# A change to a kernel

A Trainium2 kernel in raw Bass. Each change is traced through the code before it is run; then its result is given, and at the end why.

## The inputs

From the reference program:

~~~python
kernel_name = 'mk_sandwich_d1_jaxref_r4_3d54b5'
_drawn_inputs = setup_inputs
def setup_inputs(seed: int=0):
    np.random.seed(seed)
    _w = jnp.asarray
    def _L0_attn_setup():
        import jax, jax.numpy as jnp
        import numpy as np
        D_M = 256
        D_K = 256
        D_V = 256
        key = jax.random.key(seed)
        k1, k2, k3 = jax.random.split(key, 3)
        t = jax.random.normal(k1, (4, 512, D_M), dtype=jnp.float32)
        W_qkv = jax.random.normal(k2, (2 * D_K + D_V, D_M), dtype=jnp.float32) * (1.0 / np.sqrt(D_M))
        b_qkv = jax.random.normal(k3, (2 * D_K + D_V,), dtype=jnp.float32) * 0.01
        return {'t': t, 'W_qkv': W_qkv, 'b_qkv': b_qkv}
    _L0_attn_in = _L0_attn_setup()
    def _L0_ffn_setup():
        import jax, jax.numpy as jnp
        import numpy as np
        DIM = 256
        HIDDEN = 768
        SCALE = 1.0 / 127.0
        def _dequant(w_int, dtype):
            return w_int.astype(dtype) * jnp.asarray(SCALE, dtype)
        key = jax.random.key(seed)
        k_x, k_g, k_u, k_d = jax.random.split(key, 4)
        x = jax.random.normal(k_x, (4, 512, DIM), dtype=jnp.float32)
        w_gate = jax.random.randint(k_g, (HIDDEN, DIM), -127, 128, dtype=jnp.int32)
        w_up = jax.random.randint(k_u, (HIDDEN, DIM), -127, 128, dtype=jnp.int32)
        w_down = jax.random.randint(k_d, (DIM, HIDDEN), -127, 128, dtype=jnp.int32)
        return {'x': x, 'w_gate': w_gate, 'w_up': w_up, 'w_down': w_down}
    _L0_ffn_in = _L0_ffn_setup()
    _d = {'L0_attn_t': _L0_attn_in['t'], 'L0_attn_W_qkv': _L0_attn_in['W_qkv'], 'L0_attn_b_qkv': _L0_attn_in['b_qkv'], 'L0_ffn_w_gate': _L0_ffn_in['w_gate'], 'L0_ffn_w_up': _L0_ffn_in['w_up'], 'L0_ffn_w_down': _L0_ffn_in['w_down']}
    _x0 = _d['L0_attn_t']
    _d['L0_attn_t'] = jax.random.normal(jax.random.fold_in(jax.random.key(seed), 1), (16, 1024, 256), dtype=_x0.dtype)
    del _x0
    return _d
def setup_inputs(seed=0):
    import zlib
    import numpy as np
    out = dict(_drawn_inputs(seed))
    spreads = {}
    factors = {}
    for name, (base, spread) in spreads.items():
        noise = np.random.default_rng([zlib.crc32(name.encode()), seed]).standard_normal(out[name].shape)
        drawn = base * np.exp(spread * noise) if base else spread * noise
        out[name] = jnp.asarray(drawn.astype(out[name].dtype))
    for name, factor in factors.items():
        out[name] = (out[name] * factor).astype(out[name].dtype)
    return out
~~~

## The kernel

This version passes the check below. Parts that the changes do not touch are left out, as marked.

~~~python
# ... lines 1 to 11 stand in the diff
        self.count = {}
    def put(self, engine, fn, waits=(), sig=None, step=1):
        got = None
        if sig is not None:
            self.count[sig] = self.count.get(sig, 0) + step
            got = (sig, self.count[sig])
        self.ops[engine].append((fn, [w for w in waits if w is not None], sig, step))
        return got
    def play(self, engine, handle, sems, part, seen, *args):
        for fn, waits, sig, step in part:
            for name, value in waits:
                if seen.get(name, 0) < value:
                    handle.wait_ge(sems[name], value)
                    seen[name] = value
            inst = fn(handle, *args)
            if sig is not None:
# ... lines 28 to 34 stand in the diff
    AX = mybir.AxisListType
    ctx = ExitStack()
    with ctx:
        def sb(name, shape, dt=f32):
            return ctx.enter_context(nc.sbuf_tensor(name, shape, dt))
# ... lines 40 to 63 stand in the diff
        bvb = sb("bvb", [128, D])
        one1 = sb("one1", [1, 128])
        ones = sb("ones", [128, 1])
        mhalf = sb("mhalf", [128, NT])
# ... lines 68 to 73 stand in the diff
        st4, mv4, rs4 = sb("st4", [128, 4, 6]), sb("mv4", [128, 4, 2]), sb("rs4", [128, 4])
        nmx = sb("nmx", [128, 4])
        rsum = sb("rsum", [128, 8])
        rinv = sb("rinv", [128, 8])
        SB = [pb("S0", [128, 1024]), pb("S1", [128, 1024])]
        TB = [pb("T0", [128, 512]), pb("T1", [128, 512])]
        OB = [pb("O0", [128, 512]), pb("O1", [128, 512])]
        q = Queues()
        put = q.put
        sfree = [(), ()]
        tfree = [(), ()]
        ofree = [(), ()]
        tturn = [0]
        def tbank():
# ... lines 88 to 104 stand in the diff
            terms = []
            for sh, sl, mh, ml in pairs:
                terms += [(sh, mh), (sh, ml), (sl, mh)]
            for i, (s, m) in enumerate(terms):
                last = pe.matmul(out, s, m, start=(start and i == 0), stop=(stop and i == len(terms) - 1))
            return last
        wq_s = X[1][:, 0:6, :]
        stage = [gs[:, 0:4, :], gs[:, 4:6, :], ft[:, :, :], hf[:, 0, :].rearrange("p (c d) -> p c d", d=D)]
        d_t = [yt[:, 0:3, :].rearrange("p a b -> p (a b)"), yn[:, 0:3, :].rearrange("p a b -> p (a b)")]
        l_w = put("act", lambda e: e.dma_start(wq_s, wqkv_d.rearrange("(c p) d -> p c d", p=128)), (), "d_wqkv", 16)
        l_b = put("act", lambda e: e.dma_start(b1[:, :], b_d.rearrange("(a n) -> a n", a=1)), (), "d_bias", 16)
        loads = {}
        def load_x(b, after=()):
            loads[b] = put("sp", lambda e: e.dma_start(X[b % 2][:, :, :], x_d[b, :, :].rearrange("(p t) d -> p t d", t=NT)),
                           after, f"d_x{b % 2}", 16)
        halves = [put("sp", lambda e, h=h: e.dma_start(
            X[0][:, 4 * h:4 * h + 4, :], x_d[0, :, :].rearrange("(p t) d -> p t d", t=NT)[:, 4 * h:4 * h + 4, :]), (), f"d_x0{'ab'[h]}", 16)
            for h in range(2)]
        for w, (dram, name) in enumerate(((wg_d, "d_g"), (wu_d, "d_u"))):
            for n, (c0, c1) in enumerate(((0, 4), (4, 6))):
                l = put("sp", lambda e, w=w, n=n, c0=c0, c1=c1, dram=dram: e.dma_start(
                    stage[2 * w + n].bitcast(i32), dram[c0 * 128:c1 * 128, :].rearrange("(c p) d -> p c d", p=128)), (), name, 16)
            if w == 0:
                l_g = l
        l_u = l
        for i in range(2):
            l_d = put("sp", lambda e, i=i: e.dma_start(d_t[i].bitcast(i32), wd_d[i * 128:(i + 1) * 128, :]), (), "d_d", 16)
        c_id = put("pool", lambda e: e.memset(ident[:, :], 0.0), (), "p_const")
        c_id = put("pool", lambda e: e.affine_select(out=ident[:, :], in_=ident[:, :], compare_op=ALU.not_equal,
                                                     fill=1.0, base=0, pattern=[[-1, 128]], channel_multiplier=1),
                   [c_id], "p_const")
        c_on = put("pool", lambda e: e.memset(ones[:, :], 1.0), (), "p_const")
        c_on = put("pool", lambda e: e.memset(one1[:, :], 1.0), (), "p_const")
        c_on = put("pool", lambda e: e.memset(mhalf[:, :], -0.5), (), "p_const")
        last = {}
        def norm_stats(srcs, st, mv, ts, waits, after):
            got = [put("dve", lambda e, s=s, t=t: e.bn_stats(st[:, t, :], s), w, "v_st") for s, t, w in zip(srcs, ts, waits)]
# ... lines 142 to 149 stand in the diff
            X_ = X[b % 2]
            for t0, t1 in parts:
# ... lines 152 to 158 stand in the diff
            X_ = X[b % 2]
            for t in range(NT):
                last[f"xn{t}"] = put("dve", lambda e, t=t: e.tensor_scalar(
                    xn[:, t, :], X_[:, t, :], scalar1=mv1[:, t, 0:1], scalar2=rs1[:, t:t + 1],
                    op0=ALU.subtract, op1=ALU.mult), [last[f"rs1_{t}"], last.get(f"xl{t}"), last.get("xT_pe")], "v_xn")
# ... lines 164 to 179 stand in the diff
                                                  start=True, stop=True), [l_b, c_on], "t_w")
        v0 = put("dve", lambda e: e.tensor_copy(bq[:, :], pb_[:, 0:2]), [m], "v_w")
        for dj in range(2):
# ... lines 183 to 196 stand in the diff
            else:
                k, ps, free = None, *bank
            n = len(blocks)
            m = put("pe", lambda e, **_: [
                e.transpose(ps[:, j * 128:(j + 1) * 128], blk, ident[:, :]) for j, blk in enumerate(blocks)][-1],
                    [*ready, *free], "t_tr")
# ... lines 203 to 209 stand in the diff
        V_ok = []
# ... lines 211 to 224 stand in the diff
                [xn[:, t + j, d * 128:(d + 1) * 128] for d in range(2) for j in range(2)],
                xTh[:, :, t * 128:(t + 2) * 128], xTl[:, :, t * 128:(t + 2) * 128],
                [last[f"xn{t + 1}"], c_id], [last.get("S")], bank)
        def zproj(b, g):
            for dj in range(2):
                k = tbank()
                m = put("pe", lambda e, k=k, dj=dj, **_: mm3(e, TB[k][:, :], [
# ... lines 232 to 240 stand in the diff
            k, col = i % 2, i * 128
            m = None
            for half in range(2):
                m = put("pe", lambda e, half=half, **_: mm3(e, SB[k][:, half * 512:(half + 1) * 512], [
                    (zTh[:, dj, col:col + 128], zTl[:, dj, col:col + 128],
                     xTh[:, dj, half * 512:(half + 1) * 512], xTl[:, dj, half * 512:(half + 1) * 512]) for dj in range(2)]),
# ... lines 247 to 260 stand in the diff
            last[f"exp{c}"] = e_
            last[f"e{i}"] = e_
        def ptrans(b, g, t):
            i = 4 * g + t
            pbuf = i % 3
            for half in range(2):
                m, ok = transposed([P[:, pbuf, (4 * half + j) * 128:(4 * half + j + 1) * 128] for j in range(4)],
                                   PTh[:, 4 * half:4 * half + 4, t * 128:(t + 1) * 128],
                                   PTl[:, 4 * half:4 * half + 4, t * 128:(t + 1) * 128],
                                   [last[f"e{i}"]], [last.get("PV"), last.get("DN")])
                last[f"PTok{half}"] = ok
            last[f"PT{pbuf}"] = m
        def pv(b, g, between=None):
            last[f"rinv{g}"] = put("dve", lambda e: e.reciprocal(rinv[:, 4 * g:4 * g + 4], rsum[:, 4 * g:4 * g + 4]),
                                   [last[f"e{4 * g + 3}"], last.get(f"Y{g}")], "v_rinv")
            for dh in range(2):
                for q0 in range(0, NT, 4):
                    if between:
                        between(2 * dh + q0 // 4)
                    m = put("pe", lambda e, dh=dh, q0=q0, **_: mm3(e, OB[dh][:, :], [
                        (xh[:, kt, dh * 128:(dh + 1) * 128], xl[:, kt, dh * 128:(dh + 1) * 128],
                         PTh[:, kt, :], PTl[:, kt, :]) for kt in range(q0, q0 + 4)], q0 == 0, q0 == 4),
                            [*last[f"PTok{q0 // 4}"], last["xhat"], *ofree[dh]], "t_PV")
                last[f"PVm{dh}"] = m
# ... lines 285 to 291 stand in the diff
            todo = []
            for t0 in ts[::2]:
                pair = []
                for t in (t0, t0 + 1):
                    if t == 3 and between:
                        between()
                    out, free, setfree = banks(t)
                    m = put("pe", lambda e, t=t, out=out, **_: mm3(e, out, [
                        (oTh[:, dh, t * 128:(t + 1) * 128], oTl[:, dh, t * 128:(t + 1) * 128],
                         Vh[:, dh, :], Vl[:, dh, :]) for dh in range(2)]),
                            [*last["oT"], *V_ok, *free], "t_Y")
                    pair.append((t, out))
                last["Yp"] = m
                todo.append((m, pair, setfree))
            last["Ytodo"] = todo
        def after_y(b, g):
            X_ = X[b % 2]
            for m, pair, setfree in last["Ytodo"]:
                ys = []
                for t, out in pair:
                    i = 4 * g + t
                    ys.append(put("dve", lambda e, t=t, i=i, out=out: e.scalar_tensor_tensor(
                        out=yt[:, t, :], in0=out, scalar=rinv[:, i:i + 1], in1=bvb[:, :], op0=ALU.mult, op1=ALU.add),
                            [m, last[f"rinv{g}"], last.get(f"yadd{t}"), last.get("wprep"), bias_ok], "v_y"))
                last[f"Y{g}"] = ys[-1]
                setfree(ys[-1])
# ... lines 318 to 324 stand in the diff
                n = put("dve", lambda e, t=t: e.tensor_scalar(
                    yt[:, t, :], yt[:, t, :], scalar1=mv2[:, t, 0:1], scalar2=rs2[:, t:t + 1],
                    op0=ALU.subtract, op1=ALU.mult), [r], "v_yn")
                last[f"yadd{t}"] = put("pool", lambda e, t=t, i=i: e.tensor_tensor(
                    out=X_[:, i, :], in0=X_[:, i, :], in1=yt[:, t, :], op=ALU.add),
                    [n, last["xnorm_of"][b]], "p_x2")
                if t == 1:
                    yield
            yield
            for t0 in (0, 2):
                ts = (t0, t0 + 1)
# ... lines 336 to 342 stand in the diff
                last[f"yn{t}"] = put("dve", lambda e, t=t, i=i: e.tensor_scalar(
                    yn[:, t, :], X_[:, i, :], scalar1=mv3[:, t, 0:1], scalar2=rs3[:, t:t + 1],
                    op0=ALU.subtract, op1=ALU.mult), [r, last.get(f"ynT{t}")], "v_yn2")
                if t == 1:
                    yield
        def ytrans(b, g, banks=(None, None)):
            for t in (1, 3):
                m, ok = transposed(
                    [yn[:, t - 1, 0:128], yn[:, t, 0:128], yn[:, t - 1, 128:256], yn[:, t, 128:256]],
                    yTh[:, :, (t - 1) * 128:(t + 1) * 128], yTl[:, :, (t - 1) * 128:(t + 1) * 128],
                    [last[f"yn{t}"]], [last.get("GU")], banks[t // 2])
                last[f"ynT{t}"] = last[f"ynT{t - 1}"] = m
            last["yT"] = ok
        def passes(e, out, terms, start=True, stop=True):
            for i, (s_, m_) in enumerate(terms):
                last_ = e.matmul(out, s_, m_, start=(start and i == 0), stop=(stop and i == len(terms) - 1))
            return last_
        def gate_up(b, g, c):
            k, r = c % 2, c % 3
            for n, (wh, wl) in enumerate(((Gh, Gl), (Uh, Ul))):
                cs = slice(c * 128, (c + 1) * 128)
                m = put("pe", lambda e, three, n=n, wh=wh, wl=wl: passes(
                    e, SB[k][:, n * 512:(n + 1) * 512],
                    [(wh[:, di, cs], yTh[:, di, :]) for di in range(2)] +
                    [(wl[:, di, cs], yTh[:, di, :]) for di in range(2) if three], stop=False),
                        [last["yT"][0], *sfree[k]], "t_GU")
                m = put("pe", lambda e, three, n=n, wh=wh: passes(
# ... lines 370 to 379 stand in the diff
            for d in ([c - 1] if c else []) + ([c] if c == NC - 1 else []):
                hsplit(g, d)
        def hsplit(g, c):
            r, p = c % 3, last[f"p{c}"]
# ... lines 384 to 390 stand in the diff
        def down(b, g, between=None, at_once=False):
            X_ = X[b % 2]
            done, outs = [], {}
            for t in range(4):
                if t == 3 and between:
                    between()
                k = t // 2
                out = OB[k][:, (t % 2) * 256:(t % 2) * 256 + 256]
                for c0, c1 in (((0, NC - 3), (NC - 3, NC - 2), (NC - 2, NC - 1), (NC - 1, NC)) if t == 0 else ((0, NC),)):
                    ts_ = slice(t * 128, (t + 1) * 128)
                    m = put("pe", lambda e, three, out=out, c0=c0, c1=c1, ts_=ts_: passes(
                        e, out, [(h_[:, c, ts_], w_[:, c, :]) for c in range(c0, c1)
                                 for h_, w_ in ((PTh, Wh), (PTl, Wh), *(((PTh, Wl),) if three else ()))],
                        c0 == 0, c1 == NC),
                            [*last[f"hT{c1 - 1}"], *ofree[k]], "t_DN")
                last["DN"] = m
                outs[t] = out
                if t % 2 == 0:
# ... lines 409 to 415 stand in the diff
            last["down"] = (b, g, done)
        def down_end(b, g, done, ts=range(4)):
            X_ = X[b % 2]
            final = len(ts) == 2
            for t in ts:
                i, k = 4 * g + t, t // 2
                m, r, out = done[t]
                n = put("dve", lambda e, t=t, out=out: e.tensor_scalar(
                    ft[:, t, :], out, scalar1=mv4[:, t, 0:1], scalar2=rs4[:, t:t + 1],
                    op0=ALU.subtract, op1=ALU.mult), [m, r, last.get(f"fadd{t}")], "v_f")
                last[f"fn{t}"] = n
                a = put("dve" if final else "pool", lambda e, t=t, i=i: e.tensor_tensor(
                    out=X_[:, i, :], in0=X_[:, i, :], in1=ft[:, t, :], op=ALU.add), [n], "v_out" if final else "p_out")
                last[f"fadd{t}"] = a
                if t % 2 == 1:
                    ofree[k] = (n,)
            i0, i1 = 4 * g + ts[0], 4 * g + ts[-1] + 1
            o = put("sp", lambda e: e.dma_start(out_d[b, :, :].rearrange("(p t) d -> p t d", t=NT)[:, i0:i1, :],
                                               X_[:, i0:i1, :]), [a], f"d_out{b % 2}", 16)
            last[f"out{b % 2}"] = o
        def t_banks():
            pair = {}
            def banks(t):
                if t % 2 == 0:
                    pair["k"] = tbank()
                    free = tfree[pair["k"]]
                else:
                    free = ()
                k = pair["k"]
                def setfree(y):
                    tfree[k] = (y,)
                return TB[k][:, (t % 2) * 256:(t % 2) * 256 + 256], free, setfree
            return banks
        def s_half(k, j):
            return SB[k][:, j * 512:(j + 1) * 512], sfree[k]
        def s_used(k, readers):
            sfree[k] = (*sfree[k], *readers)
        def s_banks(k):
            first, ys = sfree[k], []
            def banks(t):
                def setfree(y):
                    ys.append(y)
                    sfree[k] = tuple(ys)
                return SB[k][:, t * 256:(t + 1) * 256], first, setfree
            return banks
        for t in range(0, NT, 2):
            xtrans(0, t)
        zproj(0, 0)
        zproj(0, 1)
        def ffn_weights():
            cv = []
            for n in range(4):
                cv.append(put("dve", lambda e, n=n: e.tensor_copy(stage[n], stage[n].bitcast(i32)), [(l_g, l_u)[n // 2]], "v_w"))
# ... lines 469 to 489 stand in the diff
            last["fl"] = r
        def ffn_flag():
            k = tbank()
            m = put("pe", lambda e, k=k, **_: e.matmul(TB[k][0:1, 0:1], fl[:, 4:5], ones[:, 0:1], start=True, stop=True),
                    [last["fl"], c_on, *tfree[k]], "t_w")
            last["flag"] = put("dve", lambda e, k=k: e.tensor_copy(flag[0:1, 0:1], TB[k][0:1, 0:1]), [m], "v_w")
            tfree[k] = (last["flag"],)
        prep = ffn_weights()
        def step(side, n=1):
            for _ in range(n):
                next(side, None)
        for b in range(B):
            more = b + 1 < B
            scores(b, 0, 0)
            if b:
                down(b - 1, 1)
            expo(b, 0, 0)
            xsplit(b, (0, 1))
            if b == 0:
                value_weights()
                load_x(1, V_ok)
            for t in (1, 2, 3):
                scores(b, 0, t)
                ptrans(b, 0, t - 1)
                expo(b, 0, t)
                if t == 1 and b:
                    down_end(*last["down"])
                    if more:
                        load_x(b + 1, [last[f"out{(b + 1) % 2}"]])
                xsplit(b, (2 * t, 2 * t + 1))
            scores(b, 1, 0)
            ptrans(b, 0, 3)
            expo(b, 1, 0)
            scores(b, 1, 1)
            expo(b, 1, 1)
            if b:
                pv(b, 0)
            else:
                pv(b, 0, between=lambda n: step(prep, (1, 3, 3, 3)[n]))
                step(prep, 99)
            if more:
                stats1(b + 1)
                xnorm(b + 1)
            pv_out(b, 0)
            if b == 0:
                ffn_flag()
                n_prologue = len(q.ops["pe"])
            ptrans(b, 1, 0)
            scores(b, 1, 2)
            ptrans(b, 1, 1)
            expo(b, 1, 2)
            scores(b, 1, 3)
            ptrans(b, 1, 2)
            expo(b, 1, 3)
            ymm(b, 0, range(4), s_banks(0), between=lambda: ptrans(b, 1, 3))
            side = after_y(b, 0)
            if more:
                xtrans(b + 1, 0, s_half(1, 0))
                xtrans(b + 1, 2, s_half(1, 1))
                s_used(1, last["xT0"])
            step(side, 4)
            def read_first(n):
                if n == 2:
                    pv_out(b, 1, (0,))
                    step(side, 4)
            pv(b, 1, between=read_first)
            pv_out(b, 1, (1,))
            step(side, 99)
            if more:
                zproj(b + 1, 0)
            ytrans(b, 0, (s_half(0, 0), s_half(0, 1)))
            s_used(0, last["yT"])
            if more:
                xtrans(b + 1, 4, s_half(1, 0))
                xtrans(b + 1, 6, s_half(1, 1))
                s_used(1, last["xT1"])
            ymm(b, 1, range(4), t_banks())
            side = after_y(b, 1)
            step(side)
            for c, n in enumerate((1, 1, 1, 1, 1, 0)):
# ... lines 570 to 576 left out
            for c in range(NC):
# ... lines 578 to 584 left out
        def _(e):
# ... lines 586 to 589 left out
        def _(e):
            q.play("pool", e, sems, q.ops["pool"], {})
        @block.scalar
        def _(e):
            q.play("act", e, sems, q.ops["act"], {})
        @block.vector
        def _(e):
            q.play("dve", e, sems, q.ops["dve"], {})
        @block.tensor
        def _(e):
            def run(part, seen, three):
                for fn, waits, sig, step in part:
                    for name, value in waits:
                        if seen.get(name, 0) < value:
                            e.wait_ge(sems[name], value)
                            seen[name] = value
                    inst = fn(e, three=three)
                    if sig is not None:
                        inst.then_inc(sems[sig], step)
# ... lines 609 to 617 left out
def kernel(**inputs):
    import numpy as _np
    import concourse.bacc as _bacc
    from concourse import mybir as _mybir
    from concourse.bass_utils import run_bass_kernel_spmd as _run
    nc = _bacc.Bacc("TRN2", target_bir_lowering=False, num_devices=1)
    arrays, args = {}, []
    for name in _INS:
        a = _np.ascontiguousarray(inputs[name])
        arrays[f"in_{name}"] = a
        args.append(nc.dram_tensor(f"in_{name}", a.shape, _mybir.dt.from_np(a.dtype), kind="ExternalInput").ap())
    out = nc.dram_tensor("out_x", (B, N, D), _mybir.dt.float32, kind="ExternalOutput").ap()
# ... lines 630 to 632 left out
~~~

## The check

Each version is built for the chip and then run in the instruction-level simulator with its race detector on. The run must end, and the outputs must be finite and agree with the reference within bounds. A version can fail by a data race, a semaphore race, a deadlock, NaN or inf, wrong values, a read of memory that it has not written, or a refusal by the build. The simulator fills memory that was never written with NaN and refuses most reads of bytes that still belong to an earlier tile.

## Change 1, to the kernel above

~~~diff
--- before.py
+++ after.py
@@ -1,11 +1,16 @@
 import concourse.bass as bass
 from concourse import mybir
 from contextlib import ExitStack
+import math
 B, N, D, F = 16, 1024, 256, 768
 NT = N // 128
 NC = F // 128
 EPS = 1e-5
 SCALE = 1.0 / 127.0
+XS = 2.0 ** 11
+LNP = 15.0 * math.log(2.0)
+OS = 2.0 ** -25
+ZS = 2.0 ** -20
 class Queues:
     def __init__(self):
         self.ops = {e: [] for e in ("pe", "act", "dve", "pool", "sp")}
@@ -28,7 +33,7 @@
                 inst.then_inc(sems[sig], step)
 def sandwich(nc, x_d, wqkv_d, b_d, wg_d, wu_d, wd_d, out_d):
     f32 = mybir.dt.float32
-    f32r = mybir.dt.float32r
+    f16 = mybir.dt.float16
     i32 = mybir.dt.int32
     ALU = mybir.AluOpType
     ACT = mybir.ActivationFunctionType
@@ -40,24 +45,24 @@
         def pb(name, shape):
             return ctx.enter_context(nc.psum_tensor(name, shape, f32))
         X = [sb(f"X{i}", [128, NT, D]) for i in range(2)]
-        xh, xl = sb("xh", [128, NT, D], f32r), sb("xl", [128, NT, D], f32r)
-        xTh, xTl = sb("xTh", [128, 2, N], f32r), sb("xTl", [128, 2, N], f32r)
-        zTh, zTl = sb("zTh", [128, 2, N], f32r), sb("zTl", [128, 2, N], f32r)
+        xh, xl = sb("xh", [128, NT, D], f16), sb("xl", [128, NT, D], f16)
+        xTh, xTl = sb("xTh", [128, 2, N], f16), sb("xTl", [128, 2, N], f16)
+        zTh, zTl = sb("zTh", [128, 2, N], f16), sb("zTl", [128, 2, N], f16)
         P = sb("P", [128, 3, N])
-        PTh, PTl = sb("PTh", [128, NT, 512], f32r), sb("PTl", [128, NT, 512], f32r)
-        oTh, oTl = sb("oTh", [128, 2, 512], f32r), sb("oTl", [128, 2, 512], f32r)
-        yTh, yTl = sb("yTh", [128, 2, 512], f32r), sb("yTl", [128, 2, 512], f32r)
+        PTh, PTl = sb("PTh", [128, NT, 512], f16), sb("PTl", [128, NT, 512], f16)
+        oTh, oTl = sb("oTh", [128, 2, 512], f16), sb("oTl", [128, 2, 512], f16)
+        yTh, yTl = sb("yTh", [128, 2, 512], f16), sb("yTl", [128, 2, 512], f16)
         xn = sb("xn", [128, NT, D])
         yt = sb("yt", [128, 4, D])
         yn = sb("yn", [128, 4, D])
         hf = sb("hf", [128, 3, 512])
         gs = sb("gs", [128, NC, D])
         ft = sb("ft", [128, 4, D])
-        Ah, Al = sb("Ah", [128, 2, D], f32r), sb("Al", [128, 2, D], f32r)
-        Vh, Vl = sb("Vh", [128, 2, D], f32r), sb("Vl", [128, 2, D], f32r)
-        Gh, Gl = sb("Gh", [128, 2, F], f32r), sb("Gl", [128, 2, F], f32r)
-        Uh, Ul = sb("Uh", [128, 2, F], f32r), sb("Ul", [128, 2, F], f32r)
-        Wh, Wl = sb("Wh", [128, NC, D], f32r), sb("Wl", [128, NC, D], f32r)
+        Ah, Al = sb("Ah", [128, 2, D], f16), sb("Al", [128, 2, D], f16)
+        Vh, Vl = sb("Vh", [128, 2, D], f16), sb("Vl", [128, 2, D], f16)
+        Gh, Gl = sb("Gh", [128, 2, F], f16), sb("Gl", [128, 2, F], f16)
+        Uh, Ul = sb("Uh", [128, 2, F], f16), sb("Ul", [128, 2, F], f16)
+        Wh, Wl = sb("Wh", [128, NC, D], f16), sb("Wl", [128, NC, D], f16)
         cb = sb("cb", [128, 2])
         bq = sb("bq", [128, 2])
         b1 = sb("b1", [1, 3 * D])
@@ -68,6 +73,13 @@
         ident = sb("ident", [128, 128])
         fl = sb("fl", [128, 8])
         flag = sb("flag", [1, 1], i32)
+        am = sb("am", [128, 6])
+        ax = sb("ax", [1, 6])
+        pw = sb("pw", [1, 16])
+        sc1 = sb("sc1", [128, 6])
+        sc2 = sb("sc2", [128, 6])
+        zw = sb("zw", [128, 2, 512])
+        mxs = sb("mxs", [128, 4])
         st1, mv1, rs1 = sb("st1", [128, NT, 6]), sb("mv1", [128, NT, 2]), sb("rs1", [128, NT])
         st2, mv2, rs2 = sb("st2", [128, 4, 6]), sb("mv2", [128, 4, 2]), sb("rs2", [128, 4])
         st3, mv3, rs3 = sb("st3", [128, 4, 6]), sb("mv3", [128, 4, 2]), sb("rs3", [128, 4])
@@ -88,17 +100,15 @@
             i = tturn[0] % 2
             tturn[0] += 1
             return i
-        def f(ap):
-            return ap.bitcast(f32)
-        def split(src, hi, lo, ready, after=(), bias=None):
-            if bias is None:
+        def split(src, hi, lo, ready, after=(), scale=None):
+            if scale is None:
                 h = put("act", lambda e: e.activation(hi, src, ACT.Copy), [ready, *after], "a_hi")
-                l = put("dve", lambda e: e.tensor_tensor(out=lo, in0=src, in1=f(hi), op=ALU.subtract),
+                l = put("dve", lambda e: e.tensor_tensor(out=lo, in0=src, in1=hi, op=ALU.subtract),
                         [ready, h, *after], "v_lo")
             else:
-                h = put("act", lambda e: e.activation(hi, src, ACT.Identity, bias=bias), [ready, *after], "a_hi")
-                l = put("dve", lambda e: e.scalar_tensor_tensor(out=lo, in0=src, scalar=bias, in1=f(hi),
-                                                               op0=ALU.add, op1=ALU.subtract),
+                h = put("act", lambda e: e.activation(hi, src, ACT.Copy, scale=scale), [ready, *after], "a_hi")
+                l = put("dve", lambda e: e.scalar_tensor_tensor(out=lo, in0=src, scalar=scale, in1=hi,
+                                                               op0=ALU.mult, op1=ALU.subtract),
                         [ready, h, *after], "v_lo")
             return h, l
         def mm3(pe, out, pairs, start=True, stop=True):
@@ -142,8 +152,9 @@
             for t, a, w in zip(ts, got, after):
                 m = put("dve", lambda e, t=t: e.bn_aggr(mv[:, t, :], st[:, t, :]), [a, w], "v_mv")
             return m
-        def inv_std(rs, mv, eps, waits, sig):
-            a = put("pool", lambda e: e.tensor_scalar(rs, mv, scalar1=eps, scalar2=None, op0=ALU.add), waits, sig)
+        def inv_std(rs, mv, eps, waits, sig, mul=None):
+            a = put("pool", lambda e: e.tensor_scalar(rs, mv, scalar1=eps, scalar2=mul, op0=ALU.add,
+                                                      **({} if mul is None else {"op1": ALU.mult})), waits, sig)
             return put("pool", lambda e: e.tensor_tensor(out=rs, in0=rs, in1=mhalf[:, 0:rs.shape[1]], op=ALU.pow),
                        [a, c_on], sig)
         def stats1(b, parts=((0, NT),)):
@@ -152,7 +163,7 @@
                 ready = halves[t0 // 4] if b == 0 else loads[b]
                 m = norm_stats([X_[:, t, :] for t in range(t0, t1)], st1, mv1, range(t0, t1), [[ready]] * NT,
                                [last.get(f"xn{t}") for t in range(t0, t1)])
-                r = inv_std(rs1[:, t0:t1], mv1[:, t0:t1, 1], EPS, [m], "p_rs1")
+                r = inv_std(rs1[:, t0:t1], mv1[:, t0:t1, 1], EPS, [m], "p_rs1", XS ** -2)
                 for t in range(t0, t1):
                     last[f"rs1_{t}"] = r
         def xnorm(b):
@@ -164,16 +175,11 @@
             last["xnorm_of"] = {**last.get("xnorm_of", {}), b: last[f"xn{NT - 1}"]}
         stats1(0, ((0, 4), (4, 8)))
         xnorm(0)
+        pa = SB[0].rearrange("p (a n) -> p a n", a=2)[:, :, 0:D]
         for di in range(2):
-            ps = SB[0][:, di * 512:di * 512 + D]
-            m = put("pe", lambda e, di=di, ps=ps, **_: [
-                e.matmul(ps, wq_s[:, c, di * 128:(di + 1) * 128], wq_s[:, 2 + c, :],
+            m_A = put("pe", lambda e, di=di, **_: [
+                e.matmul(pa[:, di, :], wq_s[:, c, di * 128:(di + 1) * 128], wq_s[:, 2 + c, :],
                          start=(c == 0), stop=(c == 1)) for c in range(2)][-1], [l_w], "t_w")
-            h = put("act", lambda e, di=di, ps=ps: e.activation(Ah[:, di, :], ps, ACT.Copy, scale=1.0 / 16), [m], "a_hi")
-            l = put("dve", lambda e, di=di, ps=ps: e.scalar_tensor_tensor(
-                out=Al[:, di, :], in0=ps, scalar=1.0 / 16, in1=f(Ah[:, di, :]),
-                op0=ALU.mult, op1=ALU.subtract), [m, h], "v_lo")
-        A_ok = sfree[0] = (h, l)
         pb_, pc_ = OB[0], OB[1]
         for c in range(2):
             m = put("pe", lambda e, c=c, **_: e.matmul(pb_[:, c:c + 1], b1[0:1, c * 128:(c + 1) * 128], one1[0:1, 0:1],
@@ -183,14 +189,48 @@
             m = put("pe", lambda e, dj=dj, **_: [
                 e.matmul(pc_[:, dj:dj + 1], wq_s[:, 2 + c, dj * 128:(dj + 1) * 128], bq[:, c:c + 1],
                          start=(c == 0), stop=(c == 1)) for c in range(2)][-1], [l_w, v0], "t_w")
-        m = put("pe", lambda e, **_: e.matmul(pc_[:, 256:512], one1[0:1, :], b1[0:1, 2 * D:3 * D], start=True, stop=True),
+        m_b = put("pe", lambda e, **_: e.matmul(pc_[:, 256:512], one1[0:1, :], b1[0:1, 2 * D:3 * D], start=True, stop=True),
                 [c_on], "t_w")
-        v1 = put("dve", lambda e: e.tensor_scalar(cb[:, :], pc_[:, 0:2], scalar1=1.0 / 16, scalar2=None, op0=ALU.mult),
-                 [m], "v_w")
-        v2 = put("dve", lambda e: e.tensor_copy(bvb[:, :], pc_[:, 256:512]), [m], "v_w")
-        ofree[0], ofree[1] = (v0,), (v2,)
-        bias_ok = v2
-        def transposed(blocks, out_h, out_l, ready, after=(), bank=None):
+        def abs_max(n, src, waits, factor=1.0):
+            m = put("dve", lambda e: e.tensor_reduce(am[:, n:n + 1], src, axis=AX.XY if len(src.shape) == 3 else AX.X,
+                                                     op=ALU.max, apply_absolute_value=True), waits, "v_w")
+            if factor != 1.0:
+                m = put("dve", lambda e: e.tensor_scalar(am[:, n:n + 1], am[:, n:n + 1], scalar1=factor, scalar2=None,
+                                                         op0=ALU.mult), [m], "v_w")
+            return m
+        def powers(c0, c1, bank, free, ready, floor):
+            n = c1 - c0
+            m = put("pe", lambda e, **_: [e.matmul(bank[0:1, (c - c0) * 128:(c - c0 + 1) * 128], am[:, c:c + 1], ident[:, :],
+                                                   start=True, stop=True) for c in range(c0, c1)][-1],
+                    [ready, c_id, *free], "t_w")
+            v = put("dve", lambda e: e.tensor_reduce(
+                ax[0:1, c0:c1], bank[0:1, 0:n * 128].rearrange("p (a n) -> p a n", n=128), axis=AX.X, op=ALU.max), [m], "v_w")
+            v = put("dve", lambda e: e.tensor_scalar(ax[0:1, c0:c1], ax[0:1, c0:c1], scalar1=floor, scalar2=None,
+                                                     op0=ALU.max), [v], "v_w")
+            up, down_ = pw[0:1, 2 * c0:2 * c0 + n], pw[0:1, 2 * c0 + n:2 * c0 + 2 * n]
+            v = put("dve", lambda e: e.tensor_scalar(up.bitcast(i32), ax[0:1, c0:c1].bitcast(i32),
+                                                     scalar1=0x7F800000, scalar2=None, op0=ALU.bitwise_and), [v], "v_w")
+            v = put("dve", lambda e: e.reciprocal(down_, up), [v], "v_w")
+            m = put("pe", lambda e, **_: e.matmul(bank[:, 384:384 + 2 * n], one1[0:1, :], pw[0:1, 2 * c0:2 * c0 + 2 * n],
+                                                  start=True, stop=True), [v, c_on], "t_w")
+            return m, [bank[:, 384 + i:385 + i] for i in range(2 * n)]
+        def scaled(dst, src, k, waits):
+            return put("dve", lambda e: e.tensor_scalar(dst, src, scalar1=k, scalar2=None, op0=ALU.mult), waits, "v_w")
+        abs_max(1, wq_s[:, 4:6, :], [l_w])
+        x0 = abs_max(0, pa, [m_A])
+        x1 = abs_max(5, pc_[:, 0:2], [m_b], 2.0 ** -10)
+        x1 = put("dve", lambda e: e.tensor_tensor(out=am[:, 0:1], in0=am[:, 0:1], in1=am[:, 5:6], op=ALU.max), [x0, x1], "v_w")
+        m, (pA, pV, iA, iV) = powers(0, 2, pb_, (v0,), x1, 2.0 ** -100)
+        sA, sC, sS, sV, eps2, iV_ = (sc1[:, n:n + 1] for n in range(6))
+        for dst, src, k in ((sA, iA, 2.0 ** 14), (sC, iA, 2.0 ** 5), (sS, pA, 2.0 ** -20), (sV, iV, 2.0 ** 14),
+                            (iV_, iV, 1.0), (eps2, iV, EPS ** 0.5)):
+            s1_ok = scaled(dst, src, k, [m])
+        s2_ok = put("dve", lambda e: e.tensor_tensor(out=eps2, in0=eps2, in1=eps2, op=ALU.mult), [s1_ok], "v_w")
+        A_ok = sfree[0] = split(pa, Ah[:, :, :], Al[:, :, :], s1_ok, scale=sA)
+        bias_ok = scaled(cb[:, :], pc_[:, 0:2], sC, [s1_ok])
+        v2 = scaled(bvb[:, :], pc_[:, 256:512], iV_, [s1_ok])
+        ofree[0], ofree[1] = (s1_ok,), (v2,)
+        def transposed(blocks, out_h, out_l, ready, after=(), bank=None, scale=None):
             if bank is None:
                 k = tbank()
                 ps, free = TB[k], tfree[k]
@@ -203,7 +243,7 @@
             src = ps[:, 0:n * 128]
             if len(out_h.shape) == 3:
                 src = src.rearrange("p (a b) -> p a b", a=out_h.shape[1])
-            h, l = split(src, out_h, out_l, m, after)
+            h, l = split(src, out_h, out_l, m, after, scale)
             if bank is None:
                 tfree[k] = (h, l)
             return m, (h, l)
@@ -211,14 +251,14 @@
         def value_weights():
             for di in range(2):
                 _, ok = transposed([wq_s[:, 4 + c, di * 128:(di + 1) * 128] for c in range(2)],
-                                   Vh[:, di, :], Vl[:, di, :], [l_w, c_id])
+                                   Vh[:, di, :], Vl[:, di, :], [l_w, c_id, s1_ok], scale=sV)
             V_ok.extend(ok)
         def xsplit(b, ts):
             for t in ts:
                 h = put("act", lambda e, t=t: e.activation(xh[:, t, :], xn[:, t, :], ACT.Copy),
                         [last[f"xn{t}"], last.get("PV")], "a_xh")
                 last[f"xl{t}"] = put("pool", lambda e, t=t: e.tensor_tensor(
-                    out=xl[:, t, :], in0=xn[:, t, :], in1=f(xh[:, t, :]), op=ALU.subtract), [h, last.get("PV")], "p_xl")
+                    out=xl[:, t, :], in0=xn[:, t, :], in1=xh[:, t, :], op=ALU.subtract), [h, last.get("PV")], "p_xl")
             last["xhat"] = last[f"xl{ts[-1]}"]
         def xtrans(b, t, bank=None):
             last["xT_pe"], last[f"xT{t // 4}"] = transposed(
@@ -232,9 +272,15 @@
                     (Ah[:, di, dj * 128:(dj + 1) * 128], Al[:, di, dj * 128:(dj + 1) * 128],
                      xTh[:, di, g * 512:(g + 1) * 512], xTl[:, di, g * 512:(g + 1) * 512]) for di in range(2)]),
                         [*A_ok, *last[f"xT{g}"], *tfree[k]], "t_z")
-                h, l = split(TB[k][:, :], zTh[:, dj, g * 512:(g + 1) * 512], zTl[:, dj, g * 512:(g + 1) * 512],
-                             m, [bias_ok, last.get("S")], bias=cb[:, dj:dj + 1])
-                tfree[k] = (h, l)
+                hi, lo = zTh[:, dj, g * 512:(g + 1) * 512], zTl[:, dj, g * 512:(g + 1) * 512]
+                h = put("act", lambda e, k=k, dj=dj, hi=hi: e.activation(hi, TB[k][:, :], ACT.Identity, bias=cb[:, dj:dj + 1],
+                                                                        scale=ZS), [m, bias_ok, last.get("S")], "a_hi")
+                w = put("dve", lambda e, k=k, dj=dj: e.tensor_scalar(zw[:, dj, :], TB[k][:, :], scalar1=ZS, scalar2=cb[:, dj:dj + 1],
+                                                                   op0=ALU.mult, op1=ALU.add), [m, bias_ok, last.get(f"zw{dj}")], "v_zw")
+                l = put("pool", lambda e, dj=dj, hi=hi, lo=lo: e.tensor_tensor(out=lo, in0=zw[:, dj, :], in1=hi, op=ALU.subtract),
+                        [w, h, last.get("S")], "p_zl")
+                last[f"zw{dj}"] = l
+                tfree[k] = (h, w)
             last[f"z{g}"] = (h, l)
         def scores(b, g, t):
             i = (4 * g + t)
@@ -247,14 +293,16 @@
                         [*last[f"z{g}"], *last[f"xT{half}"], *sfree[k]], "t_S")
             last["S"] = m
             c = i % 4
-            x = put("dve", lambda e: e.tensor_reduce(nmx[:, c:c + 1], SB[k][:, :], axis=AX.X, op=ALU.max, negate=True),
-                    [m, last.get(f"exp{c}")], "v_max")
+            x = put("dve", lambda e: e.tensor_reduce(mxs[:, c:c + 1], SB[k][:, :], axis=AX.X, op=ALU.max, negate=True),
+                    [m], "v_max")
+            x = put("dve", lambda e: e.tensor_scalar(nmx[:, c:c + 1], mxs[:, c:c + 1], scalar1=sS, scalar2=LNP,
+                                                     op0=ALU.mult, op1=ALU.add), [x, last.get(f"exp{c}")], "v_max")
             last[f"max{i}"] = x
             last[f"Sm{i}"] = m
         def expo(b, g, t):
             i = 4 * g + t
             k, c, pbuf = i % 2, i % 4, i % 3
-            e_ = put("act", lambda e: e.activation(P[:, pbuf, :], SB[k][:, :], ACT.Exp, bias=nmx[:, c:c + 1],
+            e_ = put("act", lambda e: e.activation(P[:, pbuf, :], SB[k][:, :], ACT.Exp, bias=nmx[:, c:c + 1], scale=sS,
                                                   accum_out=rsum[:, i:i + 1]),
                      [last[f"max{i}"], last.get(f"PT{pbuf}"), last.get("wprep"), last.get(f"rinv{g}")], "a_exp")
             sfree[k] = (e_,)
@@ -285,7 +333,7 @@
             last["PV"] = m
         def pv_out(b, g, dhs=(0, 1)):
             for dh in dhs:
-                h, l = split(OB[dh][:, :], oTh[:, dh, :], oTl[:, dh, :], last[f"PVm{dh}"], [last.get("Yp")])
+                h, l = split(OB[dh][:, :], oTh[:, dh, :], oTl[:, dh, :], last[f"PVm{dh}"], [last.get("Yp")], OS)
                 ofree[dh] = (h, l)
                 last["oT"] = (h, l)
         def ymm(b, g, ts, banks, between=None):
@@ -318,7 +366,7 @@
                 ts = [t for t, _ in pair]
                 mv = norm_stats([yt[:, t, :] for t in ts], st2, mv2, ts, [[y] for y in ys], [last.get(f"yadd{t}") for t in ts])
                 yield
-            r = inv_std(rs2[:, :], mv2[:, :, 1], EPS, [mv], "p_rs2")
+            r = inv_std(rs2[:, :], mv2[:, :, 1], eps2, [mv, s2_ok], "p_rs2")
             yield
             for t in range(4):
                 i = 4 * g + t
@@ -336,7 +384,7 @@
                 mv = norm_stats([X_[:, 4 * g + t, :] for t in ts], st3, mv3, ts, [[last[f"yadd{t}"]] for t in ts],
                                 [last.get(f"yn{t}") for t in ts])
                 yield
-            r = inv_std(rs3[:, :], mv3[:, :, 1], EPS, [mv], "p_rs3")
+            r = inv_std(rs3[:, :], mv3[:, :, 1], EPS, [mv], "p_rs3", XS ** -2)
             yield
             for t in range(4):
                 i = 4 * g + t
@@ -370,10 +418,10 @@
                     e, SB[k][:, n * 512:(n + 1) * 512], [(wh[:, di, cs], yTl[:, di, :]) for di in range(2)], start=False),
                         [last["yT"][1]], "t_GU")
                 if n == 0:
-                    s = put("act", lambda e: e.activation(hf[:, r, :], SB[k][:, 0:512], ACT.Silu, scale=SCALE),
-                            [m, last.get("wprep"), last.get(f"hl{r}"), last.get(f"hh{r}")], "a_silu")
+                    s = put("act", lambda e: e.activation(hf[:, r, :], SB[k][:, 0:512], ACT.Silu, scale=sc2[:, 3:4]),
+                            [m, last["sc2"], last.get("wprep"), last.get(f"hl{r}"), last.get(f"hh{r}")], "a_silu")
             last["GU"] = m
-            p = put("dve", lambda e: e.scalar_tensor_tensor(out=hf[:, r, :], in0=SB[k][:, 512:1024], scalar=SCALE,
+            p = put("dve", lambda e: e.scalar_tensor_tensor(out=hf[:, r, :], in0=SB[k][:, 512:1024], scalar=sc2[:, 4:5],
                                                             in1=hf[:, r, :], op0=ALU.mult, op1=ALU.mult), [m, s], "v_h")
             sfree[k] = (s, p)
             last[f"p{c}"] = p
@@ -384,7 +432,7 @@
             hh = put("act", lambda e: e.activation(PTh[:, c, :], hf[:, r, :], ACT.Copy),
                      [p, last["PV"], last.get("DN")], "a_hh")
             eng = "dve" if c >= NC - 2 - (g == 0) else "pool"
-            hl = put(eng, lambda e: e.tensor_tensor(out=PTl[:, c, :], in0=hf[:, r, :], in1=f(PTh[:, c, :]), op=ALU.subtract),
+            hl = put(eng, lambda e: e.tensor_tensor(out=PTl[:, c, :], in0=hf[:, r, :], in1=PTh[:, c, :], op=ALU.subtract),
                      [p, hh, last["PV"], last.get("DN")], "v_hl" if eng == "dve" else "p_hl")
             last[f"hh{r}"], last[f"hl{r}"] = hh, hl
             last[f"hT{c}"] = (hh, hl)
@@ -409,7 +457,7 @@
                     continue
                 ts = (t - 1, t)
                 mv = norm_stats([outs[u] for u in ts], st4, mv4, ts, [[m]] * 2, [last.get(f"fn{u}") for u in ts])
-                r = inv_std(rs4[:, t - 1:t + 1], mv4[:, t - 1:t + 1, 1], EPS * 127.0 * 127.0, [mv, last.get(f"fn{t}")], "p_rs4")
+                r = inv_std(rs4[:, t - 1:t + 1], mv4[:, t - 1:t + 1, 1], sc2[:, 5:6], [mv, last["sc2"], last.get(f"fn{t}")], "p_rs4")
                 done += [(m, r, outs[u]) for u in ts]
                 if at_once:
                     down_end(b, g, done, ts)
@@ -469,21 +517,43 @@
             for i in range(2):
                 cd = put("dve", lambda e, i=i: e.tensor_copy(d_t[i], d_t[i].bitcast(i32)), [l_d], "v_w")
             yield
+            for n in range(2):
+                abs_max(2 + n, stage[2 * n], [cv[2 * n]])
+                v = abs_max(5, stage[2 * n + 1], [cv[2 * n + 1]])
+                v = put("dve", lambda e, n=n: e.tensor_tensor(out=am[:, 2 + n:3 + n], in0=am[:, 2 + n:3 + n], in1=am[:, 5:6],
+                                                              op=ALU.max), [v], "v_w")
+            abs_max(4, d_t[0], [cd])
+            v = abs_max(5, d_t[1], [cd])
+            v = put("dve", lambda e: e.tensor_tensor(out=am[:, 4:5], in0=am[:, 4:5], in1=am[:, 5:6], op=ALU.max), [v], "v_w")
+            k = tbank()
+            m, (pG, _, _, iG, iU, iD) = powers(2, 5, TB[k], tfree[k], v, 1.0)
+            sW = [sc2[:, n:n + 1] for n in range(3)]
+            for dst, src, f_ in ((sW[0], iG, 2.0 ** 6), (sW[1], iU, 2.0 ** 6), (sW[2], iD, 2.0 ** 6),
+                                 (sc2[:, 3:4], pG, SCALE * 2.0 ** -17), (sc2[:, 4:5], iG, 2.0 ** -13),
+                                 (sc2[:, 5:6], iG, 2.0 ** 10 * EPS ** 0.5 / (SCALE * SCALE))):
+                w_s = scaled(dst, src, f_, [m])
+            tfree[k] = (w_s,)
+            for n, f_ in enumerate((2.0 ** -6, 2.0 ** -6)):
+                v = put("dve", lambda e, n=n, f_=f_: e.scalar_tensor_tensor(
+                    out=sc2[:, 5:6], in0=sc2[:, 5:6], scalar=f_, in1=sW[n + 1], op0=ALU.mult, op1=ALU.mult), [w_s], "v_w")
+            last["sc2"] = put("dve", lambda e: e.tensor_tensor(out=sc2[:, 5:6], in0=sc2[:, 5:6], in1=sc2[:, 5:6], op=ALU.mult),
+                              [v], "v_w")
+            yield
             for w, (h_, l_) in enumerate(((Gh, Gl), (Uh, Ul))):
                 for c0, c1 in ((0, 4), (4, 6)):
                     src = stage[2 * w + c0 // 4]
                     for di in range(2):
                         m, w_ok = transposed([src[:, c - c0, di * 128:(di + 1) * 128] for c in range(c0, c1)],
                                              h_[:, di, c0 * 128:c1 * 128], l_[:, di, c0 * 128:c1 * 128],
-                                             [cv[2 * w + c0 // 4], c_id])
+                                             [cv[2 * w + c0 // 4], w_s, c_id], scale=sW[w])
                         yield
             for c0 in range(0, NC, 2):
                 m, w_ok = transposed([d_t[j % 2][:, (c0 + j // 2) * 128:(c0 + j // 2 + 1) * 128] for j in range(4)],
-                                     Wh[:, c0:c0 + 2, :], Wl[:, c0:c0 + 2, :], [cd, c_id])
+                                     Wh[:, c0:c0 + 2, :], Wl[:, c0:c0 + 2, :], [cd, w_s, c_id], scale=sW[2])
                 yield
             last["wprep"] = m
             for n, w in enumerate((Gl, Ul, Wl)):
-                r = put("dve", lambda e, n=n, w=w: e.tensor_reduce(fl[:, n:n + 1], f(w[:, :, :]), axis=AX.XY, op=ALU.max,
+                r = put("dve", lambda e, n=n, w=w: e.tensor_reduce(fl[:, n:n + 1], w[:, :, :], axis=AX.XY, op=ALU.max,
                                                                    apply_absolute_value=True), [*w_ok], "v_w")
             r = put("dve", lambda e: e.tensor_reduce(fl[:, 3:4], fl[:, 0:3], axis=AX.X, op=ALU.max), [r], "v_w")
             r = put("dve", lambda e: e.tensor_scalar(fl[:, 4:5], fl[:, 3:4], scalar1=0.0, scalar2=None, op0=ALU.not_equal), [r], "v_w")
~~~

### Trace

1. The diff, in its order.
- `math`, XS, LNP, OS and ZS are added. The hi/lo pairs go from f32r to f16.
- New SBUF: am, ax, pw, sc1, sc2, zw, mxs.
- `split` takes a scale. `inv_std` takes `mul`.
- Prologue: `pa` views two SB[0] banks. `abs_max`, `powers` and `scaled` fill am, ax, pw, sc1 and use OB[0].
- `zproj` writes zw on DVE and zTl on Pool (v_zw, p_zl).
- `scores` goes through mxs. `expo` scales by sS. `pv_out` scales by OS.
- rs2 to rs4 take new eps or `mul`. `gate_up` uses sc2[3] and sc2[4].
- `ffn_weights` computes am[2:5], powers on a T bank, sc2[0:6], and then the scaled transposes.

2. Space. Halving the hi/lo pairs frees far more than zw (4 KiB) adds. No sum is needed.

3. Scale of the attention part. am is masked to its exponent, so A < 2·pA and A·2^14/pA < 2^15, inside f16. rs1 becomes ((var+EPS)·2^-22)^-0.5 = 2^11/std. z in PSUM is 2^25/pA times the true product. ZS leaves 2^5/pA, which matches sC = 2^5·iA on the bias. Scores carry 2^16/pA, and sS = pA·2^-20 leaves the 1/16. P is at most 2^15. PV carries 2^26, and OS leaves 2. With V at 2^14/pV and rsum carrying 2^15, y comes out as y/pV. bvb carries iV, and eps2 = (iV·sqrt(EPS))^2. The values are consistent.

4. Scale of the FFN. Integer weights reach 127, so the power is 64 and 2^6/64 = 1; the hi part is exact and the lo part is 0. Gate PSUM is iG·2^17, and sc2[3] = pG·SCALE·2^-17. Up PSUM times iG·2^-13 leaves iU·iG·2^4. Down gives K = 2^10·iG·iU·iD. sc2[5] is meant to be (K·sqrt(EPS)/SCALE^2)^2. That needs factor iU (through sW[1]·2^-6), then factor iD (through sW[2]·2^-6), then a square. The arithmetic closes if each update sees the one before it.

5. Prologue order. `abs_max(0, pa, [m_A])` reads both banks after the A matmuls. am[:,5:6] is reduced, then multiplied with wait `[m]`. The max waits for `[x0, x1]`. `powers(0, 2, pb_, (v0,), x1, ...)` overwrites OB[0] columns 0 to 255 after v0 has read them. The DVE chain reduce, floor, mask, reciprocal waits on each `v`. The broadcast matmul to columns 384 to 387 waits for `v`, so PE and DVE are not in the bank together. The six `scaled` calls write separate sc1 columns, and `s2_ok` waits on `s1_ok`, the last one. am[:,1] is read by PE under a later v_w value. Every read-after-write here has a wait.

6. Operands. The Pool subtractions in `zproj` and `xsplit` read zw, zTh, xn and xh, all SBUF. `eps2` and sc2[:,5:6] are `[P,1]` SBUF scalars. DVE takes at most one PSUM tensor in each new op. The mask immediate 0x7F800000 is used with i32 in and out; the Trainium skill says an immediate in bit-vector mode is a raw pattern. How the builder encodes it is not printed.

7. zproj. Could zw be overwritten while Pool reads it? The write waits for `last.get(f"zw{dj}")`, which is the p_zl token. tfree becomes (h, w), the two PSUM readers. zTl waits on `last.get("S")`. `scores` waits on `last[f"z{g}"]` = (h, l) of dj = 1, whose counts include dj = 0. This closes.

8. scores. mxs[:, c] is written after `[m]` only. Its reader from four tiles ago is covered, because each later nmx op waits for a v_max value above that reader's. nmx waits on x and on the exp token. This closes.

9. ffn_weights, maxima. n = 0: reduce to am[2], reduce to am[5], max waits `[v]`. n = 1: the reduce to am[5] waits only on cv, after the n = 0 max read am[5]. That is a same-engine write after a read two instructions back, with no wait between them; the reads of am[5] all wait for its write.

10. ffn_weights, sc2[5]. The sixth `scaled` writes sc2[5] and returns w_s. Then the loop runs `for n, f_ in enumerate((2.0 ** -6, 2.0 ** -6)): v = put("dve", ... out=sc2[:, 5:6], in0=sc2[:, 5:6], ... in1=sW[n + 1] ..., [w_s], "v_w")`.
   - Let w_s be v_w = W. Trip n = 0 waits v_w >= W, reads sc2[5], writes sc2[5], and brings v_w to W+1.
   - Trip n = 1 also waits for `[w_s]`, so v_w >= W. `play` finds `seen["v_w"]` already at W and emits no wait at all. It reads sc2[5], which trip 0 has just been issued to write.
   - Does another wait stand between them? The two are adjacent on DVE in put order, with no generator yield between. None does.
   - Does DVE order close it? The Trainium skill's VectorE page says the DRAIN does not make a same-engine read-after-write safe: without a semaphore a `[P,1]` result consumed by the next op was read stale.
   - The square after the loop waits for `[v]` = W+2, which comes too late for the pair.

11. Does anything else cover that pair? The other in-place chains (ax, am factor, eps2, fl) name the previous token. Here `v` is assigned and never passed to the second trip. Both trips are on the executed path: `ffn_weights` is stepped in `pv(0, 0)` for b = 0. If the read were stale, eps for rs4 would lack iU^2 = 1/4096, still a tiny term next to the variance, so the value comparison might not expose it. The unordered access itself remains.

12. Remaining places. Gate and down wait for `last["sc2"]`. The transposes wait on w_s. The T bank is freed by w_s, the last reader of the power columns. The semaphore creation lines are left out, so nothing is claimed on v_zw and p_zl.

13. Weighing. The scales fit f16, and the cross-engine hand-overs have waits. The unordered write and read of sc2[:, 5:6] on DVE is present on every schedule and occurs in the prologue, before any output. The forecast is that the race detector reports it. The immediate's encoding is a lesser uncertainty.

Verdict before the run: it fails with a data race (chance of passing: 7 in 100).

### Result

The version failed with a data race.

~~~text
PsumBankConflict: PSUM bank conflict (core 0): DVE READ(T0) and the earlier Activation READ(T0) both use PSUM bank 4, partitions 0-31, and nothing orders them: the earlier instruction is Activation instruction #8 and engine DVE is only synchronized with Activation instructions through #7.
Prior Instruction I-2134 : ACT Activation wait:S[v_w]>=18 out=[dt.float16@zTh_set:[[2048, 128], [1, 512]]] in=[dt.float32@T0_set:[[512, 128], [1, 512]], dt.float32@cb_set:[[2, 128], [1, 1]], 0.00000095367431640625, 0] func=ActivationFunctionType.Identity  update:S[a_hi]++1
Current Instruction I-5056 : DVE TensorScalarPtr wait:S[v_w]>=18 out=[dt.float32@zw_set:[[1024, 128], [1, 512]]] in=[dt.float32@T0_set:[[512, 128], [1, 512]], 0.00000095367431640625, dt.float32@cb_set:[[2, 128], [1, 1]]] op0=AluOpType.mult reverse0=False op1=AluOpType.add reverse1=False apply_transpose=False is_tensor_scalar_addr=False is_scalar_tensor_tensor=False is_tensor_tensor_scan=False negate_second_output=False  update:S[v_zw]++1
  Fil
~~~

## Trying a fix

The message sets a DVE read of T0, PSUM bank 4, partitions 0-31, against Activation instruction #8. Both are in `zproj`: the Identity `h` writes zTh_set and `w` writes zw_set. Each waits for v_w>=18 and the matmul, but `w` has no wait on `h`; DVE knows Activation only through #7. The old `split` made the second PSUM reader wait for `h`; the change moved that wait to the Pool subtraction, and step 7 checked bytes only. A repair that keeps both engines' reads of this bank must order the two reads. Adding `h` to `w` does so without another copy and keeps `tfree` correct. Printed neighbours also lack order: step 10's sc2[:, 5:6] update needs the previous `v`, and the am[:, 5:6] reuse in `ffn_weights` gets an explicit wait. The message's tail is cut.

~~~diff
--- before.py
+++ after.py
@@ -277,5 +277,5 @@
                                                                         scale=ZS), [m, bias_ok, last.get("S")], "a_hi")
                 w = put("dve", lambda e, k=k, dj=dj: e.tensor_scalar(zw[:, dj, :], TB[k][:, :], scalar1=ZS, scalar2=cb[:, dj:dj + 1],
-                                                                   op0=ALU.mult, op1=ALU.add), [m, bias_ok, last.get(f"zw{dj}")], "v_zw")
+                                                                   op0=ALU.mult, op1=ALU.add), [m, h, bias_ok, last.get(f"zw{dj}")], "v_zw")
                 l = put("pool", lambda e, dj=dj, hi=hi, lo=lo: e.tensor_tensor(out=lo, in0=zw[:, dj, :], in1=hi, op=ALU.subtract),
                         [w, h, last.get("S")], "p_zl")
@@ -519,10 +519,10 @@
             yield
             for n in range(2):
-                abs_max(2 + n, stage[2 * n], [cv[2 * n]])
-                v = abs_max(5, stage[2 * n + 1], [cv[2 * n + 1]])
+                v = abs_max(2 + n, stage[2 * n], [cv[2 * n]])
+                v = abs_max(5, stage[2 * n + 1], [cv[2 * n + 1], v])
                 v = put("dve", lambda e, n=n: e.tensor_tensor(out=am[:, 2 + n:3 + n], in0=am[:, 2 + n:3 + n], in1=am[:, 5:6],
                                                               op=ALU.max), [v], "v_w")
-            abs_max(4, d_t[0], [cd])
-            v = abs_max(5, d_t[1], [cd])
+            v = abs_max(4, d_t[0], [cd])
+            v = abs_max(5, d_t[1], [cd, v])
             v = put("dve", lambda e: e.tensor_tensor(out=am[:, 4:5], in0=am[:, 4:5], in1=am[:, 5:6], op=ALU.max), [v], "v_w")
             k = tbank()
@@ -536,5 +536,5 @@
             for n, f_ in enumerate((2.0 ** -6, 2.0 ** -6)):
                 v = put("dve", lambda e, n=n, f_=f_: e.scalar_tensor_tensor(
-                    out=sc2[:, 5:6], in0=sc2[:, 5:6], scalar=f_, in1=sW[n + 1], op0=ALU.mult, op1=ALU.mult), [w_s], "v_w")
+                    out=sc2[:, 5:6], in0=sc2[:, 5:6], scalar=f_, in1=sW[n + 1], op0=ALU.mult, op1=ALU.mult), [w_s, v], "v_w")
             last["sc2"] = put("dve", lambda e: e.tensor_tensor(out=sc2[:, 5:6], in0=sc2[:, 5:6], in1=sc2[:, 5:6], op=ALU.mult),
                               [v], "v_w")
~~~

DVE now reads each T bank only after the Activation read has completed, and `h` needs nothing from `w`, so no wait cycle arises. The second sc2[:, 5:6] update waits for the first, and am[:, 5:6] is rewritten only after its reader. No memory or semaphore is added. The remaining risk is a later fault or a value error in the f16 scaling that this early stop hid; passing is more likely than not. Chance of passing: 77 in 100.

The patched version passed the check.

The passing run confirms that `h` in the waits of `w` closes the conflict; the patched version was not run on a chip. The patch cures the fault and gives up the overlap of the two reads of one T bank. No run tested the `sc2` and `am` waits alone, so neither is proven to be needed. In trip n = 0 the new `am` wait orders two reductions that write different columns.

## Why change 1 failed

The rule that decides the case is on the Trainium skill's PSUM page: two engines may not use one bank and quadrant together, and a read against a read counts.

Before the change the DVE subtraction in `split` read `hi`, so its data dependence on `h` also kept the two PSUM reads apart.

The fault matters on a chip wherever the two reads overlap. The page reports this read pair raising `PSUM_COLLISION` on 20 of 20 executes, with readers mostly getting wrong data.

The trace in hindsight. The forecast was right, but by a wrong cause: steps 10 and 13 decided it on `sc2[:, 5:6]`, which the message does not name.

Step 7 is false where it ends "This closes" after "tfree becomes (h, w), the two PSUM readers". That tuple orders the next PE write behind both readers, but not the readers against each other.

Step 13 is false in "the cross-engine hand-overs have waits": ACT and DVE share a T bank with no wait between their reads.

Step 10's missing wait is real in the code, and the patched version supplies it with `[w_s, v]`. The failing run stopped at another fault and the passing run had that wait in place, so the runs neither confirm nor refute that it would have been reported. As for step 6's immediate, the build accepted it and the patched version's outputs passed; how it is encoded is still not printed.

To carry over. When a change removes the wait that stood between two engines' uses of one PSUM bank and quadrant, as where the second engine no longer reads the first one's result, check that those uses, reads included, are still ordered; a token tuple that frees the bank orders only the instructions that wait on it.
